# More table lookups by one-hot matmul over all four stages, with a shorter product ring, a new reduction and transpose schedule, and paced gathers

A Trainium2 kernel in raw Bass, reviewed for correctness before it was run.

## The reference

~~~python
import numpy as np
import jax
import jax.numpy as jnp
def _softmax(x, axis=-1):
    return jax.nn.softmax(x, axis=axis)
def _gelu(x):
    return jax.nn.gelu(x, approximate=True)
def _silu(x):
    return jax.nn.silu(x)
def _sigmoid(x):
    return jax.nn.sigmoid(x)
def _layernorm(x, axis=-1, eps=1e-05):
    m = jnp.mean(x, axis=axis, keepdims=True)
    v = jnp.var(x, axis=axis, keepdims=True)
    return (x - m) / jnp.sqrt(v + eps)
def _scatter_add(tgt, idx, src, axis=0):
    return tgt.at[idx].add(src)
def _segment_sum(src, seg, n):
    return jax.ops.segment_sum(src, seg, n)
kernel_name = 'mk_dlrm_tower_d1_rec_r8_ffe6a9'
def setup_inputs(seed: int=0):
    np.random.seed(seed)
    _w = jnp.asarray
    def _rec_inputs():
        import jax
        import jax.numpy as jnp
        _tk = jax.random.key(seed)
        dense_ctx = jax.random.normal(jax.random.fold_in(_tk, 190), (1024, 16), jnp.float32)
        ids = jnp.stack([jax.random.randint(jax.random.fold_in(_tk, 200 + f), (1024,), 0, v, jnp.int32) for f, v in enumerate([1250, 1250, 1000, 125000, 12500, 12500, 1250, 125000, 125000, 1000, 1000, 12500, 12500, 12500, 1000, 1000, 1000, 1000, 1250, 1000, 1000, 1250, 1250, 1000, 1000, 12500, 12500, 1000, 1250, 12500, 1000, 1250])], axis=1)
        tbl_0 = 0.05 * jax.random.normal(jax.random.fold_in(_tk, 500 + 0), (1250, 64), jnp.float32)
        tbl_1 = 0.05 * jax.random.normal(jax.random.fold_in(_tk, 500 + 1), (1250, 64), jnp.float32)
        tbl_2 = 0.05 * jax.random.normal(jax.random.fold_in(_tk, 500 + 2), (1000, 64), jnp.float32)
        tbl_3 = 0.05 * jax.random.normal(jax.random.fold_in(_tk, 500 + 3), (125000, 64), jnp.float32)
        tbl_4 = 0.05 * jax.random.normal(jax.random.fold_in(_tk, 500 + 4), (12500, 64), jnp.float32)
        tbl_5 = 0.05 * jax.random.normal(jax.random.fold_in(_tk, 500 + 5), (12500, 64), jnp.float32)
        tbl_6 = 0.05 * jax.random.normal(jax.random.fold_in(_tk, 500 + 6), (1250, 64), jnp.float32)
        tbl_7 = 0.05 * jax.random.normal(jax.random.fold_in(_tk, 500 + 7), (125000, 64), jnp.float32)
        tbl_8 = 0.05 * jax.random.normal(jax.random.fold_in(_tk, 500 + 8), (125000, 64), jnp.float32)
        tbl_9 = 0.05 * jax.random.normal(jax.random.fold_in(_tk, 500 + 9), (1000, 64), jnp.float32)
        tbl_10 = 0.05 * jax.random.normal(jax.random.fold_in(_tk, 500 + 10), (1000, 64), jnp.float32)
        tbl_11 = 0.05 * jax.random.normal(jax.random.fold_in(_tk, 500 + 11), (12500, 64), jnp.float32)
        tbl_12 = 0.05 * jax.random.normal(jax.random.fold_in(_tk, 500 + 12), (12500, 64), jnp.float32)
        tbl_13 = 0.05 * jax.random.normal(jax.random.fold_in(_tk, 500 + 13), (12500, 64), jnp.float32)
        tbl_14 = 0.05 * jax.random.normal(jax.random.fold_in(_tk, 500 + 14), (1000, 64), jnp.float32)
        tbl_15 = 0.05 * jax.random.normal(jax.random.fold_in(_tk, 500 + 15), (1000, 64), jnp.float32)
        tbl_16 = 0.05 * jax.random.normal(jax.random.fold_in(_tk, 500 + 16), (1000, 64), jnp.float32)
        tbl_17 = 0.05 * jax.random.normal(jax.random.fold_in(_tk, 500 + 17), (1000, 64), jnp.float32)
        tbl_18 = 0.05 * jax.random.normal(jax.random.fold_in(_tk, 500 + 18), (1250, 64), jnp.float32)
        tbl_19 = 0.05 * jax.random.normal(jax.random.fold_in(_tk, 500 + 19), (1000, 64), jnp.float32)
        tbl_20 = 0.05 * jax.random.normal(jax.random.fold_in(_tk, 500 + 20), (1000, 64), jnp.float32)
        tbl_21 = 0.05 * jax.random.normal(jax.random.fold_in(_tk, 500 + 21), (1250, 64), jnp.float32)
        tbl_22 = 0.05 * jax.random.normal(jax.random.fold_in(_tk, 500 + 22), (1250, 64), jnp.float32)
        tbl_23 = 0.05 * jax.random.normal(jax.random.fold_in(_tk, 500 + 23), (1000, 64), jnp.float32)
        tbl_24 = 0.05 * jax.random.normal(jax.random.fold_in(_tk, 500 + 24), (1000, 64), jnp.float32)
        tbl_25 = 0.05 * jax.random.normal(jax.random.fold_in(_tk, 500 + 25), (12500, 64), jnp.float32)
        tbl_26 = 0.05 * jax.random.normal(jax.random.fold_in(_tk, 500 + 26), (12500, 64), jnp.float32)
        tbl_27 = 0.05 * jax.random.normal(jax.random.fold_in(_tk, 500 + 27), (1000, 64), jnp.float32)
        tbl_28 = 0.05 * jax.random.normal(jax.random.fold_in(_tk, 500 + 28), (1250, 64), jnp.float32)
        tbl_29 = 0.05 * jax.random.normal(jax.random.fold_in(_tk, 500 + 29), (12500, 64), jnp.float32)
        tbl_30 = 0.05 * jax.random.normal(jax.random.fold_in(_tk, 500 + 30), (1000, 64), jnp.float32)
        tbl_31 = 0.05 * jax.random.normal(jax.random.fold_in(_tk, 500 + 31), (1250, 64), jnp.float32)
        _rk = jax.random.fold_in(_tk, 7)
        W_top1 = 0.0441942 * jax.random.normal(jax.random.fold_in(_tk, 801), (512, 512), jnp.float32)
        W_top2 = 0.0441942 * jax.random.normal(jax.random.fold_in(_tk, 802), (512, 256), jnp.float32)
        W_top3 = 0.0625 * jax.random.normal(jax.random.fold_in(_tk, 803), (256, 1), jnp.float32)
        b_top1 = jnp.zeros((512,), jnp.float32)
        b_top2 = jnp.zeros((256,), jnp.float32)
        return (dense_ctx, ids, tbl_0, tbl_1, tbl_2, tbl_3, tbl_4, tbl_5, tbl_6, tbl_7, tbl_8, tbl_9, tbl_10, tbl_11, tbl_12, tbl_13, tbl_14, tbl_15, tbl_16, tbl_17, tbl_18, tbl_19, tbl_20, tbl_21, tbl_22, tbl_23, tbl_24, tbl_25, tbl_26, tbl_27, tbl_28, tbl_29, tbl_30, tbl_31, W_top1, b_top1, W_top2, b_top2, W_top3)
    dense_ctx, ids, tbl_0, tbl_1, tbl_2, tbl_3, tbl_4, tbl_5, tbl_6, tbl_7, tbl_8, tbl_9, tbl_10, tbl_11, tbl_12, tbl_13, tbl_14, tbl_15, tbl_16, tbl_17, tbl_18, tbl_19, tbl_20, tbl_21, tbl_22, tbl_23, tbl_24, tbl_25, tbl_26, tbl_27, tbl_28, tbl_29, tbl_30, tbl_31, W_top1, b_top1, W_top2, b_top2, W_top3 = _rec_inputs()
    def _L0_rec_setup():
        import jax, jax.numpy as jnp
        import numpy as np
        BATCH = 256
        NUM_FIELDS = 32
        EMBED = 64
        NPAIRS = NUM_FIELDS * (NUM_FIELDS - 1) // 2
        ROW, COL = np.triu_indices(NUM_FIELDS, k=1)
        ROW = jnp.asarray(ROW)
        COL = jnp.asarray(COL)
        key = jax.random.key(seed)
        k1, k2 = jax.random.split(key)
        emb_inputs = jax.random.normal(k1, (BATCH, NUM_FIELDS, EMBED), dtype=jnp.float32)
        fan_in = NPAIRS * EMBED
        fan_out = EMBED * EMBED
        std = float(np.sqrt(2.0 / (fan_in + fan_out)))
        kernel = jax.random.normal(k2, (EMBED, NPAIRS, EMBED), dtype=jnp.float32) * std
        return {'emb_inputs': emb_inputs, 'kernel': kernel}
    _L0_rec_all = _L0_rec_setup()
    _L0_rec_in = {k: v for k, v in _L0_rec_all.items() if k in ('kernel',)}
    del _L0_rec_all
    return {'dense_ctx': dense_ctx, 'ids': ids, 'tbl_0': tbl_0, 'tbl_1': tbl_1, 'tbl_2': tbl_2, 'tbl_3': tbl_3, 'tbl_4': tbl_4, 'tbl_5': tbl_5, 'tbl_6': tbl_6, 'tbl_7': tbl_7, 'tbl_8': tbl_8, 'tbl_9': tbl_9, 'tbl_10': tbl_10, 'tbl_11': tbl_11, 'tbl_12': tbl_12, 'tbl_13': tbl_13, 'tbl_14': tbl_14, 'tbl_15': tbl_15, 'tbl_16': tbl_16, 'tbl_17': tbl_17, 'tbl_18': tbl_18, 'tbl_19': tbl_19, 'tbl_20': tbl_20, 'tbl_21': tbl_21, 'tbl_22': tbl_22, 'tbl_23': tbl_23, 'tbl_24': tbl_24, 'tbl_25': tbl_25, 'tbl_26': tbl_26, 'tbl_27': tbl_27, 'tbl_28': tbl_28, 'tbl_29': tbl_29, 'tbl_30': tbl_30, 'tbl_31': tbl_31, 'W_top1': W_top1, 'b_top1': b_top1, 'W_top2': W_top2, 'b_top2': b_top2, 'W_top3': W_top3, 'L0_rec_kernel': _L0_rec_in['kernel']}
def reference(dense_ctx, ids, tbl_0, tbl_1, tbl_2, tbl_3, tbl_4, tbl_5, tbl_6, tbl_7, tbl_8, tbl_9, tbl_10, tbl_11, tbl_12, tbl_13, tbl_14, tbl_15, tbl_16, tbl_17, tbl_18, tbl_19, tbl_20, tbl_21, tbl_22, tbl_23, tbl_24, tbl_25, tbl_26, tbl_27, tbl_28, tbl_29, tbl_30, tbl_31, W_top1, b_top1, W_top2, b_top2, W_top3, L0_rec_kernel):
    import jax
    import jax.numpy as jnp
    def _L0_rec_ref(emb_inputs, kernel):
        import jax, jax.numpy as jnp
        import numpy as np
        BATCH = 256
        NUM_FIELDS = 32
        EMBED = 64
        NPAIRS = NUM_FIELDS * (NUM_FIELDS - 1) // 2
        ROW, COL = np.triu_indices(NUM_FIELDS, k=1)
        ROW = jnp.asarray(ROW)
        COL = jnp.asarray(COL)
        p = emb_inputs[:, ROW]
        q = emb_inputs[:, COL]
        kp = jnp.einsum('bpj,ipj->bpi', p, kernel)
        outputs = jnp.sum(kp * q, axis=-1)
        return outputs[:, None, :]
    e = jnp.stack([tbl_0[ids[:, 0]], tbl_1[ids[:, 1]], tbl_2[ids[:, 2]], tbl_3[ids[:, 3]], tbl_4[ids[:, 4]], tbl_5[ids[:, 5]], tbl_6[ids[:, 6]], tbl_7[ids[:, 7]], tbl_8[ids[:, 8]], tbl_9[ids[:, 9]], tbl_10[ids[:, 10]], tbl_11[ids[:, 11]], tbl_12[ids[:, 12]], tbl_13[ids[:, 13]], tbl_14[ids[:, 14]], tbl_15[ids[:, 15]], tbl_16[ids[:, 16]], tbl_17[ids[:, 17]], tbl_18[ids[:, 18]], tbl_19[ids[:, 19]], tbl_20[ids[:, 20]], tbl_21[ids[:, 21]], tbl_22[ids[:, 22]], tbl_23[ids[:, 23]], tbl_24[ids[:, 24]], tbl_25[ids[:, 25]], tbl_26[ids[:, 26]], tbl_27[ids[:, 27]], tbl_28[ids[:, 28]], tbl_29[ids[:, 29]], tbl_30[ids[:, 30]], tbl_31[ids[:, 31]]], axis=1)
    z = _L0_rec_ref(e, L0_rec_kernel)
    z = z.reshape(z.shape[0], -1)
    h = jnp.concatenate([z, dense_ctx], axis=1)
    h = jnp.maximum(h @ W_top1 + b_top1, 0.0)
    h = jnp.maximum(h @ W_top2 + b_top2, 0.0)
    y = h @ W_top3
    return y
_drawn_inputs = setup_inputs
def setup_inputs(seed=0):
    import zlib
    import numpy as np
    out = dict(_drawn_inputs(seed))
    spreads = {'b_top1': (0.0, 0.1), 'b_top2': (0.0, 0.1)}
    factors = {'tbl_0': 8.0,
     'tbl_1': 8.0,
     'tbl_2': 8.0,
     'tbl_3': 8.0,
     'tbl_4': 8.0,
     'tbl_5': 8.0,
     'tbl_6': 8.0,
     'tbl_7': 8.0,
     'tbl_8': 8.0,
     'tbl_9': 8.0,
     'tbl_10': 8.0,
     'tbl_11': 8.0,
     'tbl_12': 8.0,
     'tbl_13': 8.0,
     'tbl_14': 8.0,
     'tbl_15': 8.0,
     'tbl_16': 8.0,
     'tbl_17': 8.0,
     'tbl_18': 8.0,
     'tbl_19': 8.0,
     'tbl_20': 8.0,
     'tbl_21': 8.0,
     'tbl_22': 8.0,
     'tbl_23': 8.0,
     'tbl_24': 8.0,
     'tbl_25': 8.0,
     'tbl_26': 8.0,
     'tbl_27': 8.0,
     'tbl_28': 8.0,
     'tbl_29': 8.0,
     'tbl_30': 8.0,
     'tbl_31': 8.0,
     'L0_rec_kernel': 8.0}
    for name, (base, spread) in spreads.items():
        noise = np.random.default_rng([zlib.crc32(name.encode()), seed]).standard_normal(out[name].shape)
        drawn = base * np.exp(spread * noise) if base else spread * noise
        out[name] = jnp.asarray(drawn.astype(out[name].dtype))
    for name, factor in factors.items():
        out[name] = (out[name] * factor).astype(out[name].dtype)
    return out
~~~

## The kernel before

This version passed the check below.

~~~python
import numpy as np
import concourse.bass as bass
import concourse.mybir as mybir
F32 = mybir.dt.float32
I32 = mybir.dt.int32
ALU = mybir.AluOpType
ACT = mybir.ActivationFunctionType
BATCH, FIELDS, EMBED, DENSE = 1024, 32, 64, 16
HID1, HID2 = 512, 256
P = 128
HALVES = 2
ROWS = BATCH // HALVES
BLOCKS = BATCH // P
GROUPS = FIELDS // 2
FOURS = FIELDS // 4
TILES = FIELDS * (FIELDS - 1) // 4
SLOTS = TILES // 2
FC = (2 * TILES + DENSE) // P
CHUNK_TILES = P // 2
N1, N2 = HID1 // P, HID2 // P
K_LOAD = 8
K_AHEAD = 3
KP_RING = 3
PROD_RING = 12
LAG = 4
RAW_RING = 4
WIDTH = 256
STAGES = (1, 1, 1, 1)
LAST = len(STAGES) - 1
STAGES_PER_HALF = ROWS // WIDTH
BATCH_UNITS = (5, 6, 5)
MIX0_ODD, GROUP_AT, MIX0_EVEN, MIX1_AT, MIX1_RING = 0, 1, 2 * GROUPS + 1, 2 * GROUPS + 2, 4
PLACES = MIX1_AT + MIX1_RING
def mixed_fields(m, i):
    if m % 2 == 0:
        return (4 * m, 4 * m + 3) if i == 0 else (4 * m + 1, 4 * m + 3)
    return (4 * m + 2, 4 * m + 1) if i == 0 else (4 * m + 2, 4 * m)
def slot_order():
    order = []
    for k in range(2, GROUPS):
        for a in range(2 * (k // 2)):
            order.append(((2 * a, (k, None)), (2 * a + 1, (k, None))))
        if k >= 5 and (k % 4 == 1 or k == GROUPS - 1):
            m = 2 * ((k - 5) // 4) if k < GROUPS - 1 else FOURS - 2
            order.append(((4 * m, (2 * m + 1, None)), (4 * m + 1, (0, m))))
            order.append(((4 * m + 4, (0, m + 1)), (4 * m + 5, (2 * m + 3, None))))
            if m % 4 == 2:
                order.append(((4 * m - 6, (1, m - 2)), (4 * m - 1, (1, m - 1))))
                order.append(((4 * m + 2, (1, m)), (4 * m + 7, (1, m + 1))))
    return order
SLOT = slot_order()
assert len(SLOT) == SLOTS
assert all(a[0] % 2 == 0 and b[0] % 2 == 1 for a, b in SLOT)
def partners(tile):
    factor, m = tile[1]
    return (2 * factor, 2 * factor + 1) if m is None else mixed_fields(m, factor)
TILE = [tile for slot in SLOT for tile in slot]
assert len({frozenset((tile[0], f)) for tile in TILE for f in partners(tile)}) == 2 * TILES
def group_place(st, k):
    return GROUP_AT + GROUPS * (st % 2) + k
def mixed_place(i, m):
    if i == 0:
        return MIX0_ODD if m % 2 else MIX0_EVEN
    return MIX1_AT + m % MIX1_RING
def factor_place(st, tile):
    factor, m = tile[1]
    return group_place(st, factor) if m is None else mixed_place(factor, m)
def groups_of(tile):
    owner, (factor, m) = tile
    return [owner // 2, factor] if m is None else [owner // 2, 2 * m, 2 * m + 1]
LOOKUP = (0, 2, 4)
SMALL, SMALL_C = 1000, 8
HOT_UNITS = 2 * SMALL_C * WIDTH // (2 * ROWS)
DENSE_AT = 24
UNIT_SLOTS = ROWS // WIDTH
UNIT = [(st, s) for st in range(len(STAGES)) for s in range(0, SLOTS, UNIT_SLOTS)]
UNITS = len(UNIT)
CHUNK_UNITS = CHUNK_TILES // (2 * UNIT_SLOTS)
def unit_slots(u):
    return range(UNIT[u][1], UNIT[u][1] + UNIT_SLOTS)
def unit_at(st, s):
    return (st * SLOTS + s) // UNIT_SLOTS
def batches():
    out = []
    for st in range(len(STAGES)):
        for c in range(0, SLOTS // UNIT_SLOTS, CHUNK_UNITS):
            first, end = c, min(c + CHUNK_UNITS, SLOTS // UNIT_SLOTS)
            for n in BATCH_UNITS:
                out.append((st, unit_at(st, 0) + first, min(n, end - first)))
                first += out[-1][2]
            assert first == end
    return out
BATCHES = batches()
BATCH_OF = [b for b, (st, u, n) in enumerate(BATCHES) for i in range(n)]
def batch_tiles(b):
    st, first, n = BATCHES[b]
    return [(2 * s + q, u, i, q) for u in range(first, first + n) for i, s in enumerate(unit_slots(u))
            for q in range(2)]
def summed_behind(b):
    st, first, n = BATCHES[b + 1]
    return first + min(LAG, n) - 1
def chunk_end(st, c):
    t = min((c + 1) * CHUNK_TILES, TILES) - 1
    return BATCH_OF[unit_at(st, t // 2)]
def mix_unit(st, m):
    k = min(2 * m + 2, GROUPS - 1)
    return unit_at(st, next(s for s in range(SLOTS) if SLOT[s][0][1] == (k, None))) + 2
def mixed_free(st, m):
    places = [mixed_place(i, m) for i in range(2)]
    before = [u for u in range(mix_unit(st, m)) for s in unit_slots(u) for tile in SLOT[s]
              if tile[1][1] is not None and mixed_place(*tile[1]) in places]
    return max(before) + 1 if before else 0
def gather_order():
    gathers, events = [], []
    for st, n in enumerate(STAGES):
        for k in range(0, GROUPS, n):
            first = len(gathers)
            if st or k not in LOOKUP:
                gathers += [(g, st) for g in range(k, k + n)]
            events.append((st, k, n, range(first, len(gathers))))
    return gathers, events
GATHER, EVENT = gather_order()
EVENT_OF = [e for e, (st, k, n, raws) in enumerate(EVENT) for r in raws]
def lookup_of(e):
    st, k, n, raws = EVENT[e]
    return LOOKUP.index(k) if st == 0 and k in LOOKUP else None
def group_event(st, k):
    return next(e for e, (s, first, n, raws) in enumerate(EVENT) if s == st and first <= k < first + n)
TRANSPOSE_AT = [0, 0, 0, 1, 2, 3, 7, 9, 13, 16, 20, 23, 28, 31, 36, 41, 43, 47, 52, 57, 61, 62, 66, 71, 74, 77, 82,
                87, 90, 93, 98, 103, 105, 109, 114, 119, 123, 124, 128, 133, 136, 139, 144, 149, 152, 155, 160, 165,
                167, 171, 176, 181, 185, 186, 190, 195, 198, 201, 206, 211, 214, 217, 222, 227]
assert len(TRANSPOSE_AT) == len(EVENT)
assert all(TRANSPOSE_AT[group_event(UNIT[u][0], g)] <= u
           for u in range(UNITS) for s in unit_slots(u) for tile in SLOT[s] for g in groups_of(tile))
def events_at(u):
    return [e for e in range(len(EVENT)) if TRANSPOSE_AT[e] == u]
def fours_at(u):
    return [m for m in range(FOURS) if mix_unit(UNIT[u][0], m) == u]
def feature_place(t, n):
    c, i = divmod(t, CHUNK_TILES)
    return c, 32 * (i % 4) + 2 * (i // 4) + n
def dense_row(n):
    used = 2 * (TILES - (FC - 1) * CHUNK_TILES) // 4
    return 32 * (n // (32 - used)) + used + n % (32 - used)
def pairwise_tower(nc, dense, ids, hot_ids, row_no, small, tables, kd, ident_in, sel_in, w1, b1, w2, b2, w3, out):
    from contextlib import ExitStack
    ctx = ExitStack()
    with ctx:
        def sb(name, shape, dt=F32):
            return ctx.enter_context(nc.sbuf_tensor(name, shape, dt))
        def sem(name):
            return ctx.enter_context(nc.semaphore(name))
        ids_sb = sb("ids_sb", [P, BLOCKS, FIELDS], I32)
        raw = sb("raw", [P, RAW_RING, 2, 2, EMBED])
        pair = sb("pair", [P, PLACES, WIDTH])
        k_sb = sb("k_sb", [P, SLOTS, P])
        prod = sb("prod", [P, PROD_RING, 2, ROWS])
        z_sb = sb("z_sb", [P, FC, BATCH])
        w3_sb = sb("w3_sb", [P, N2, 32])
        hot_ids_sb = sb("hot_ids_sb", [P, len(LOOKUP), 2 * WIDTH], I32)
        row_sb = sb("row_sb", [P, SMALL_C])
        b1_sb = sb("b1_sb", [P, N1])
        b2_sb = sb("b2_sb", [P, N2])
        ident = sb("ident", [P, P])
        ones_sel = sb("ones_sel", [P, 64])
        T_SLOTS = len(LOOKUP) * 2 * SMALL_C * EMBED // P
        table_sb = k_sb[:, SLOTS - T_SLOTS:SLOTS, :].rearrange("p a n -> p (a n)").rearrange(
            "p (i n c e) -> p i n c e", i=len(LOOKUP), n=2, c=SMALL_C)
        def hot(i, c):
            return prod[:, HOT_UNITS * i + c // 2, c % 2, :]
        W_SLOTS = (FC * HID1 + N1 * HID2) // P
        w1_sb = k_sb[:, 0:FC * N1, :].rearrange("p (c a) n -> p c (a n)", c=FC)
        w2_sb = k_sb[:, FC * N1:W_SLOTS, :].rearrange("p (c a) n -> p c (a n)", c=N1)
        h1_sb = prod[:, 0:4, :, :].rearrange("p (h a) b n -> p h (a b) n", h=HALVES)
        h2_sb = prod[:, 4:6, :, :]
        y_sb = prod[:, 6, 0, :]
        kp = [ctx.enter_context(nc.psum_tensor(f"kp{i}", [P, 2, ROWS], F32)) for i in range(KP_RING)]
        z_ps = ctx.enter_context(nc.psum_tensor("z_ps", [P, WIDTH], F32))
        tr_ps = ctx.enter_context(nc.psum_tensor("tr_ps", [P, ROWS], F32))
        K_LOADS = [(j, min(j + K_LOAD, SLOTS)) for j in range(0, SLOTS, K_LOAD)]
        ids_in = sem("ids_in")
        ids_rest_in = sem("ids_rest_in")
        consts_in = sem("consts_in")
        row_no_in = sem("row_no_in")
        hot_ids_in = [sem(f"hot_ids_in{i}") for i in range(len(LOOKUP))]
        table_in = [sem(f"table_in{i}") for i in range(len(LOOKUP))]
        hot_ready = sem("hot_ready")
        raw_in = [sem(f"raw_in{i}") for i in range(RAW_RING)]
        k_in = [sem(f"k_in{j}") for j in range(len(K_LOADS))]
        weights_in = sem("weights_in")
        dense_in = sem("dense_in")
        transposed = sem("transposed")
        evacuated = sem("evacuated")
        mixed_copied = sem("mixed_copied")
        mixed_in = [sem(f"mixed_in{i}") for i in range(MIX1_RING)]
        kp_done = sem("kp_done")
        prod_done = sem("prod_done")
        reduced = sem("reduced")
        z_out = sem("z_out")
        z_last = sem("z_last")
        mlp_done = sem("mlp_done")
        mlp_out = sem("mlp_out")
        y_stored = sem("y_stored")
        MLP = [(1, h, n) for h in range(HALVES) for n in range(N1)]
        MLP += [(2, h, n) for h in range(HALVES) for n in range(N2)] + [(3, 0, 0)]
        def mlp_at(layer, h, n):
            return MLP.index((layer, h, n))
        def mixed_use(st, m):
            return st * (FOURS // MIX1_RING) + m // MIX1_RING
        block = ctx.enter_context(nc.Block())
        @block.sync
        def _(sp):
            def load_k(j):
                first, end = K_LOADS[j]
                sp.dma_start(k_sb[:, first:end, :], kd[:, first:end, :]).then_inc(k_in[j], 16)
            def mix_across(st, m):
                sp.wait_ge(evacuated, group_event(st, 2 * m) + 1)
                if mixed_free(st, m):
                    sp.wait_ge(prod_done, mixed_free(st, m))
                low, high = slice(0, 64), slice(64, 128)
                to, of = (low, high) if m % 2 == 0 else (high, low)
                sp.dma_start(pair[to, mixed_place(1, m), :], pair[of, group_place(st, 2 * m), :]).then_inc(mixed_in[m % MIX1_RING], 16)
            def load_hot_ids(i):
                sp.dma_start(hot_ids_sb[:, i, :],
                             hot_ids[i:i + 1, :].broadcast_to([P, 2 * WIDTH])).then_inc(hot_ids_in[i], 16)
            def load_tables(i):
                sp.dma_start(table_sb[:, i, :, :, :], small[:, i, :, :, :]).then_inc(table_in[i], 16)
            load_hot_ids(0)
            sp.dma_start(row_sb[:, :], row_no).then_inc(row_no_in, 16)
            load_tables(0)
            load_hot_ids(1)
            load_tables(1)
            load_k(0)
            load_hot_ids(2)
            load_tables(2)
            for j in range(1, K_AHEAD):
                load_k(j)
            for u in range(UNITS):
                st, s = UNIT[u]
                for m in fours_at(u):
                    mix_across(st, m)
                if u == DENSE_AT:
                    sp.wait_ge(kp_done, u + 1)
                    sp.dma_start(z_sb[:, FC - 1, :], dense).then_inc(dense_in, 16)
                j = s // K_LOAD
                if st == 0 and s % K_LOAD == 0 and j + K_AHEAD < len(K_LOADS):
                    sp.wait_ge(kp_done, u + 1)
                    load_k(j + K_AHEAD)
                if st == LAST and s == W_SLOTS:
                    sp.wait_ge(kp_done, u)
                    sp.dma_start(w1_sb, w1).then_inc(weights_in, 16)
                    sp.dma_start(w2_sb, w2).then_inc(weights_in, 16)
                    sp.dma_start(w3_sb[:, :, :], w3).then_inc(weights_in, 16)
                    sp.dma_start(b1_sb[:, :], b1).then_inc(weights_in, 16)
                    sp.dma_start(b2_sb[:, :], b2).then_inc(weights_in, 16)
        @block.gpsimd
        def _(pool):
            pool.wait_ge(ids_in, 16)
            for r, (g, b) in enumerate(GATHER):
                if b and not GATHER[r - 1][1]:
                    pool.wait_ge(ids_rest_in, 16)
                if r >= RAW_RING and EVENT_OF[r - RAW_RING] != (EVENT_OF[r - RAW_RING - 1] if r > RAW_RING else None):
                    pool.wait_ge(transposed, EVENT_OF[r - RAW_RING] + 1)
                for i in range(2):
                    for n in range(2):
                        f = 2 * g + n
                        nc.gpsimd.indirect_dma_start(
                            raw[:, r % RAW_RING, i, n, :], None, tables[f],
                            bass.IndirectOffsetOnAxis(ap=ids_sb[:, 2 * b + i, f:f + 1], axis=0),
                        ).then_inc(raw_in[r % RAW_RING], 16)
        @block.scalar
        def _(act):
            act.dma_start(ids_sb[:, 0:WIDTH // P, :], ids[:, 0:WIDTH // P, :]).then_inc(ids_in, 16)
            act.dma_start(ident[:, :], ident_in).then_inc(consts_in, 16)
            act.dma_start(ones_sel[:, :], sel_in).then_inc(consts_in, 16)
            act.dma_start(ids_sb[:, WIDTH // P:, :], ids[:, WIDTH // P:, :]).then_inc(ids_rest_in, 16)
            def evacuate(e):
                st, k, n, raws = EVENT[e]
                if st >= 2 and k == 0:
                    act.wait_ge(prod_done, unit_at(st - 1, 0))
                act.wait_ge(transposed, e + 1)
                nc.scalar.activation(pair[:, group_place(st, k):group_place(st, k) + n, :],
                                     tr_ps[:, 0:n * WIDTH].rearrange("p (n w) -> p n w", n=n),
                                     ACT.Copy).then_inc(evacuated, 1)
            def mix_copies(st, m):
                act.wait_ge(evacuated, group_event(st, 2 * m + 1) + 1)
                if mixed_free(st, m):
                    act.wait_ge(prod_done, mixed_free(st, m))
                a, b = mixed_place(0, m), mixed_place(1, m)
                k = group_place(st, 2 * m)
                one, both = (slice(0, 64), slice(64, 128)) if m % 2 == 0 else (slice(64, 128), slice(0, 64))
                nc.scalar.activation(pair[one, a, :], pair[one, k, :], ACT.Copy).then_inc(mixed_copied, 1)
                nc.scalar.activation(pair[both, a:b + 1:b - a, :],
                                     pair[both, k + 1:k + 2, :].broadcast_to([64, 2, WIDTH]),
                                     ACT.Copy).then_inc(mixed_copied, 1)
            def features_out(st, c):
                act.wait_ge(reduced, chunk_end(st, c) + 1)
                nc.scalar.activation(z_sb[:, c, st * WIDTH:(st + 1) * WIDTH], z_ps[:, :], ACT.Copy).then_inc(z_out, 1)
            for u in range(UNITS):
                st, s = UNIT[u]
                for c in range(FC - 1):
                    if u == summed_behind(chunk_end(st, c)) + 1:
                        features_out(st, c)
                for e in events_at(u):
                    evacuate(e)
                for m in fours_at(u):
                    mix_copies(st, m)
            act.wait_ge(weights_in, 5 * 16)
            for i in range(len(MLP)):
                layer, h, n = MLP[i]
                src = kp[(UNITS + i) % KP_RING]
                act.wait_ge(mlp_done, i + 1)
                if i == 0:
                    act.wait_ge(reduced, len(BATCHES))
                if layer == 1:
                    nc.scalar.activation(h1_sb[:, h, n, :], src[:, 0, :], ACT.Relu,
                                         bias=b1_sb[:, n:n + 1]).then_inc(mlp_out, 1)
                elif layer == 2:
                    nc.scalar.activation(h2_sb[:, h, n, :], src[:, 0, :], ACT.Relu,
                                         bias=b2_sb[:, n:n + 1]).then_inc(mlp_out, 1)
                else:
                    nc.scalar.activation(y_sb[0:64, :], src[0:64, 0, :], ACT.Copy).then_inc(mlp_out, 1)
            act.wait_ge(mlp_out, len(MLP))
            act.dma_start(out, y_sb[0:64:32, :]).then_inc(y_stored, 16)
            act.wait_ge(y_stored, 16)
        @block.vector
        def _(dve):
            def add_dense(st):
                dve.wait_ge(reduced, chunk_end(st, FC - 1) + 1)
                dve.wait_ge(dense_in, 16)
                last = z_sb[:, FC - 1, st * WIDTH:(st + 1) * WIDTH]
                nc.vector.tensor_tensor(last, z_ps[:, :], last, ALU.add).then_inc(z_last, 1)
            def wait_factors(st, tiles):
                for owner, (k, m) in tiles:
                    if m is None:
                        dve.wait_ge(evacuated, group_event(st, k) + 1)
                    else:
                        dve.wait_ge(mixed_copied, 2 * (st * FOURS + m + 1))
                        if k == 1:
                            dve.wait_ge(mixed_in[m % MIX1_RING], 16 * (mixed_use(st, m) + 1))
            dve.wait_ge(row_no_in, 16)
            for i in range(len(LOOKUP)):
                dve.wait_ge(hot_ids_in[i], 16)
                for c in range(SMALL_C):
                    nc.vector.tensor_scalar(hot(i, c), hot_ids_sb[:, i, :], row_sb[:, c:c + 1], None,
                                            ALU.is_equal).then_inc(hot_ready, 1)
            for u in range(UNITS):
                st, s = UNIT[u]
                if u < PROD_RING and u % HOT_UNITS == 0:
                    dve.wait_ge(transposed, group_event(0, LOOKUP[u // HOT_UNITS]) + 1)
                if st and u == summed_behind(chunk_end(st - 1, FC - 1)) + 1:
                    add_dense(st - 1)
                if u >= PROD_RING and BATCH_OF[u - PROD_RING] != BATCH_OF[u - PROD_RING - 1]:
                    dve.wait_ge(reduced, BATCH_OF[u - PROD_RING] + 1)
                tiles = [tile for x in unit_slots(u) for tile in SLOT[x]]
                if len({factor_place(st, tile) for tile in tiles}) == 1:
                    wait_factors(st, tiles[:1])
                    place = factor_place(st, tiles[0])
                    dve.wait_ge(kp_done, u + 1)
                    nc.vector.tensor_tensor(
                        prod[:, u % PROD_RING, :, :].rearrange("p q (i n) -> p (q i) n", i=UNIT_SLOTS),
                        kp[u % KP_RING][:, :, :].rearrange("p q (i n) -> p (q i) n", i=UNIT_SLOTS),
                        pair[:, place:place + 1, :].broadcast_to([P, 2 * UNIT_SLOTS, WIDTH]),
                        ALU.mult).then_inc(prod_done, 1)
                else:
                    wait_factors(st, tiles)
                    dve.wait_ge(kp_done, u + 1)
                    for i in range(UNIT_SLOTS):
                        a, b = [factor_place(st, tile) for tile in tiles[2 * i:2 * i + 2]]
                        last = nc.vector.tensor_tensor(prod[:, u % PROD_RING, :, i * WIDTH:(i + 1) * WIDTH],
                                                       kp[u % KP_RING][:, :, i * WIDTH:(i + 1) * WIDTH],
                                                       pair[:, a:b + 1:b - a, :], ALU.mult)
                    last.then_inc(prod_done, 1)
            add_dense(LAST)
        @block.tensor
        def _(pe):
            pe.wait_ge(consts_in, 2 * 16)
            def transpose_event(e):
                st, k, n, raws = EVENT[e]
                if e:
                    pe.wait_ge(evacuated, e)
                lookup = lookup_of(e)
                if lookup is not None:
                    pe.wait_ge(table_in[lookup], 16)
                    for c in range(SMALL_C):
                        pe.wait_ge(hot_ready, SMALL_C * lookup + c + 1)
                        for i in range(2):
                            last = nc.tensor.matmul(tr_ps[64 * i:64 * i + 64, 0:WIDTH], table_sb[:, lookup, i, c, :],
                                                    hot(lookup, c)[:, i * WIDTH:(i + 1) * WIDTH],
                                                    start=(c == 0), stop=(c == SMALL_C - 1), skip_group_check=True)
                for r in raws:
                    g, b = GATHER[r]
                    pe.wait_ge(raw_in[r % RAW_RING], (r // RAW_RING + 1) * 4 * 16)
                    for i in range(2):
                        to = (g - k) * WIDTH + i * P
                        last = nc.tensor.transpose(tr_ps[:, to:to + P],
                                                   raw[:, r % RAW_RING, i, :, :].rearrange("p a n -> p (a n)"),
                                                   ident[:, :])
                last.then_inc(transposed, 1)
            def products(u):
                st, s = UNIT[u]
                if u >= KP_RING:
                    pe.wait_ge(prod_done, u - KP_RING + 1)
                for i, x in enumerate(unit_slots(u)):
                    if st == 0 and x % K_LOAD == 0:
                        pe.wait_ge(k_in[x // K_LOAD], 16)
                    for q in range(2):
                        owner = SLOT[x][q][0]
                        rows = slice(64 * q, 64 * q + 64)
                        pe.wait_ge(evacuated, group_event(st, owner // 2) + 1)
                        last = nc.tensor.matmul(kp[u % KP_RING][:, q, i * WIDTH:(i + 1) * WIDTH], k_sb[rows, x, :],
                                                pair[rows, group_place(st, owner // 2), :],
                                                start=True, stop=True)
                last.then_inc(kp_done, 1)
            def reductions(b):
                st, first, n = BATCHES[b]
                tiles = batch_tiles(b)
                c = tiles[0][0] // CHUNK_TILES
                if tiles[0][0] == 0 and st:
                    pe.wait_ge(z_last, st)
                elif tiles[0][0] and tiles[0][0] % CHUNK_TILES == 0:
                    pe.wait_ge(z_out, st * (FC - 1) + c)
                pe.wait_ge(prod_done, first + n)
                for t, u, i, q in tiles:
                    g = t % 4
                    col = 2 * ((t % CHUNK_TILES) // 4)
                    last = nc.tensor.matmul(z_ps[32 * g:32 * g + 32, :], ones_sel[:, 30 - col:62 - col],
                                            prod[:, u % PROD_RING, q, i * WIDTH:(i + 1) * WIDTH],
                                            start=(t % CHUNK_TILES < 4),
                                            stop=(t % CHUNK_TILES >= CHUNK_TILES - 4 or t >= TILES - 4),
                                            skip_group_check=True)
                last.then_inc(reduced, 1)
            def mlp_step(i):
                layer, h, n = MLP[i]
                after = (h + 1) * STAGES_PER_HALF
                if i < KP_RING:
                    pe.wait_ge(prod_done, UNITS + i - KP_RING + 1)
                else:
                    pe.wait_ge(mlp_out, i - KP_RING + 1)
                dst = kp[(UNITS + i) % KP_RING]
                if layer == 1:
                    for c in range(FC):
                        if c < FC - 1:
                            pe.wait_ge(z_out, (after - 1) * (FC - 1) + c + 1)
                        else:
                            pe.wait_ge(z_last, after)
                        last = nc.tensor.matmul(dst[:, 0, :], w1_sb[:, c, n * P:(n + 1) * P],
                                                z_sb[:, c, h * ROWS:(h + 1) * ROWS],
                                                start=(c == 0), stop=(c == FC - 1))
                elif layer == 2:
                    for c in range(N1):
                        pe.wait_ge(mlp_out, mlp_at(1, h, c) + 1)
                        last = nc.tensor.matmul(dst[:, 0, :], w2_sb[:, c, n * P:(n + 1) * P], h1_sb[:, h, c, :],
                                                start=(c == 0), stop=(c == N1 - 1))
                else:
                    for c in range(N2):
                        for half in range(HALVES):
                            pe.wait_ge(mlp_out, mlp_at(2, half, c) + 1)
                            last = nc.tensor.matmul(dst[32 * half:32 * half + 32, 0, :], w3_sb[:, c, :],
                                                    h2_sb[:, half, c, :], start=(c == 0), stop=(c == N2 - 1),
                                                    skip_group_check=True)
                last.then_inc(mlp_done, 1)
            for u in range(UNITS):
                for e in events_at(u):
                    transpose_event(e)
                products(u)
                b = BATCH_OF[u]
                if b and u == summed_behind(b - 1):
                    reductions(b - 1)
            pe.wait_ge(weights_in, 5 * 16)
            mlp_step(0)
            reductions(len(BATCHES) - 1)
            for i in range(1, len(MLP)):
                mlp_step(i)
def kernel(**inputs):
    import numpy as _np
    import concourse.bacc as _bacc
    from concourse import mybir as _mybir
    from concourse.bass_utils import run_bass_kernel_spmd as _run
    tables = [_np.asarray(inputs[f"tbl_{f}"]) for f in range(FIELDS)]
    small = [f for f in range(FIELDS) if tables[f].shape[0] == SMALL][:2 * len(LOOKUP)]
    others = [f for f in range(FIELDS) if f not in small]
    field_at = [small.pop(0) if i // 2 in LOOKUP else others.pop(0) for i in range(FIELDS)]
    tables = [tables[f] for f in field_at]
    small = _np.zeros((2 * len(LOOKUP), P * SMALL_C, EMBED), _np.float32)
    for i in range(len(LOOKUP)):
        for n in range(2):
            small[2 * i + n, 0:SMALL] = tables[2 * LOOKUP[i] + n]
    small = small.reshape(len(LOOKUP), 2, P, SMALL_C, EMBED).transpose(2, 0, 1, 3, 4)
    pair_no = {}
    for r in range(FIELDS):
        for c in range(r + 1, FIELDS):
            pair_no[(r, c)] = len(pair_no)
    pairs = len(pair_no)
    kin = _np.asarray(inputs["L0_rec_kernel"])
    k_order = _np.zeros((SLOTS, 2, 2), _np.int64)
    w1_rows = _np.zeros((FC, P), _np.int64)
    for s in range(SLOTS):
        for q in range(2):
            owner = SLOT[s][q][0]
            for n, partner in enumerate(partners(SLOT[s][q])):
                first, second = field_at[owner], field_at[partner]
                p = pair_no[(min(first, second), max(first, second))]
                k_order[s, owner % 2, n] = p if first < second else pairs + p
                w1_rows[feature_place(2 * s + q, n)] = p
    dense = _np.asarray(inputs["dense_ctx"])
    dense_rows = _np.zeros((P, BATCH), dense.dtype)
    for n in range(DENSE):
        w1_rows[FC - 1, dense_row(n)] = pairs + n
        dense_rows[dense_row(n)] = dense[:, n]
    kt = _np.concatenate([kin.transpose(2, 1, 0), kin], axis=1)
    kt = kt[:, k_order.reshape(-1), :].reshape(EMBED, SLOTS, 2, 2, EMBED)
    kd = kt.transpose(2, 0, 1, 3, 4).reshape(P, SLOTS, P)
    w1 = _np.asarray(inputs["W_top1"])[w1_rows.reshape(-1)].reshape(FC, P, HID1).transpose(1, 0, 2)
    w2 = _np.asarray(inputs["W_top2"]).reshape(N1, P, HID2).transpose(1, 0, 2)
    w3 = _np.zeros((P, N2, 32), _np.float32)
    w3[:, :, 0] = _np.asarray(inputs["W_top3"]).reshape(N2, P).transpose(1, 0)
    b1 = _np.asarray(inputs["b_top1"]).reshape(N1, P).transpose(1, 0)
    b2 = _np.asarray(inputs["b_top2"]).reshape(N2, P).transpose(1, 0)
    ids_in = _np.asarray(inputs["ids"])[:, field_at]
    ids = ids_in.reshape(BLOCKS, P, FIELDS).transpose(1, 0, 2)
    hot_ids = _np.stack([ids_in[0:WIDTH, 2 * k:2 * k + 2].transpose(1, 0).reshape(-1) for k in LOOKUP])
    row_no = _np.arange(P * SMALL_C, dtype=_np.float32).reshape(P, SMALL_C)
    sel = _np.zeros((P, 64), _np.float32)
    sel[0:64, 30] = 1.0
    sel[64:128, 31] = 1.0
    arrays = {"dense": dense_rows, "ids": ids, "hot_ids": hot_ids, "row_no": row_no, "small": small, "ident": _np.eye(P, dtype=_np.float32), "sel": sel}
    for f in range(FIELDS):
        arrays[f"tbl_{f}"] = tables[f]
    arrays.update(kd=kd, w1=w1, b1=b1, w2=w2, b2=b2, w3=w3)
    nc = _bacc.Bacc("TRN2", target_bir_lowering=False, num_devices=1)
    feed, ap = {}, {}
    for name, a in arrays.items():
        a = _np.ascontiguousarray(a)
        feed[f"in_{name}"] = a
        ap[name] = nc.dram_tensor(f"in_{name}", a.shape, _mybir.dt.from_np(a.dtype), kind="ExternalInput").ap()
    out = nc.dram_tensor("out_y", (HALVES, ROWS), _mybir.dt.float32, kind="ExternalOutput").ap()
    pairwise_tower(nc, ap["dense"], ap["ids"], ap["hot_ids"], ap["row_no"], ap["small"], [ap[f"tbl_{f}"] for f in range(FIELDS)], ap["kd"],
                   ap["ident"], ap["sel"], ap["w1"], ap["b1"], ap["w2"], ap["b2"], ap["w3"], out)
    r = _run(nc, [feed], core_ids=[0])
    return r.results[0]["out_y"].reshape(BATCH, 1)
~~~

## The change

With the change, ten of the 64 group loads, up from three, run as one-hot matmuls instead of indirect gathers. Four run at the start of stage 0 and two in each later stage, and the later ones use a resident copy of two table pairs. Their one-hot masks are made by the Vector engine between product units into a buffer of their own, paid for by cutting the product ring from 12 to 8 units and reducing in batches of four units. The Pool engine spaces out its gather bursts with short memsets, and the transpose schedule is retimed to suit.

~~~diff
--- before.py
+++ after.py
@@ -20,16 +20,16 @@
 N1, N2 = HID1 // P, HID2 // P
 K_LOAD = 8
 K_AHEAD = 3
 KP_RING = 3
-PROD_RING = 12
-LAG = 4
+PROD_RING = 8
+LAG = 3
 RAW_RING = 4
 WIDTH = 256
 STAGES = (1, 1, 1, 1)
 LAST = len(STAGES) - 1
 STAGES_PER_HALF = ROWS // WIDTH
-BATCH_UNITS = (5, 6, 5)
+BATCH_UNITS = (4, 4, 4, 4)
 MIX0_ODD, GROUP_AT, MIX0_EVEN, MIX1_AT, MIX1_RING = 0, 1, 2 * GROUPS + 1, 2 * GROUPS + 2, 4
 PLACES = MIX1_AT + MIX1_RING
 def mixed_fields(m, i):
     if m % 2 == 0:
@@ -67,11 +67,16 @@
     return group_place(st, factor) if m is None else mixed_place(factor, m)
 def groups_of(tile):
     owner, (factor, m) = tile
     return [owner // 2, factor] if m is None else [owner // 2, 2 * m, 2 * m + 1]
-LOOKUP = (0, 2, 4)
+LOOKUP = ((0, 0), (0, 2), (0, 4), (0, 6), (1, 2), (1, 6), (2, 2), (2, 6), (3, 2), (3, 6))
+EARLY = 4
+SMALL_GROUPS = tuple(k for st, k in LOOKUP[:EARLY])
+LATE_GROUPS = tuple(k for st, k in LOOKUP[EARLY:EARLY + 2])
+assert all(LOOKUP[i][1] == LATE_GROUPS[i % 2] for i in range(EARLY, len(LOOKUP)))
 SMALL, SMALL_C = 1000, 8
 HOT_UNITS = 2 * SMALL_C * WIDTH // (2 * ROWS)
+BURST, REST, REST_COLS = 4, 4, 576
 DENSE_AT = 24
 UNIT_SLOTS = ROWS // WIDTH
 UNIT = [(st, s) for st in range(len(STAGES)) for s in range(0, SLOTS, UNIT_SLOTS)]
 UNITS = len(UNIT)
@@ -114,25 +119,33 @@
     gathers, events = [], []
     for st, n in enumerate(STAGES):
         for k in range(0, GROUPS, n):
             first = len(gathers)
-            if st or k not in LOOKUP:
+            if (st, k) not in LOOKUP:
                 gathers += [(g, st) for g in range(k, k + n)]
             events.append((st, k, n, range(first, len(gathers))))
     return gathers, events
 GATHER, EVENT = gather_order()
 EVENT_OF = [e for e, (st, k, n, raws) in enumerate(EVENT) for r in raws]
 def lookup_of(e):
     st, k, n, raws = EVENT[e]
-    return LOOKUP.index(k) if st == 0 and k in LOOKUP else None
+    return LOOKUP.index((st, k)) if (st, k) in LOOKUP else None
 def group_event(st, k):
     return next(e for e, (s, first, n, raws) in enumerate(EVENT) if s == st and first <= k < first + n)
-TRANSPOSE_AT = [0, 0, 0, 1, 2, 3, 7, 9, 13, 16, 20, 23, 28, 31, 36, 41, 43, 47, 52, 57, 61, 62, 66, 71, 74, 77, 82,
-                87, 90, 93, 98, 103, 105, 109, 114, 119, 123, 124, 128, 133, 136, 139, 144, 149, 152, 155, 160, 165,
-                167, 171, 176, 181, 185, 186, 190, 195, 198, 201, 206, 211, 214, 217, 222, 227]
+TRANSPOSE_AT = [0, 0, 0, 1, 2, 4, 7, 10, 11, 17, 23, 27, 31, 39, 43, 47, 51, 55, 62, 63, 64, 66, 69, 72, 73, 79, 85,
+                89, 93, 101, 105, 109, 113, 117, 124, 125, 126, 128, 131, 134, 135, 141, 147, 151, 155, 163, 167,
+                171, 175, 179, 186, 187, 188, 190, 193, 196, 197, 203, 209, 213, 217, 225, 229, 233]
 assert len(TRANSPOSE_AT) == len(EVENT)
 assert all(TRANSPOSE_AT[group_event(UNIT[u][0], g)] <= u
            for u in range(UNITS) for s in unit_slots(u) for tile in SLOT[s] for g in groups_of(tile))
+def look_event(i):
+    return group_event(*LOOKUP[i])
+def hot_units(i):
+    end = TRANSPOSE_AT[look_event(i)] - 1
+    first = max(end - 2 * SMALL_C, TRANSPOSE_AT[look_event(i - 1)] + 1)
+    return [first + c * (end - first) // SMALL_C for c in range(SMALL_C)]
+def hots_behind(u):
+    return [(i, c) for i in range(EARLY, len(LOOKUP)) for c, at in enumerate(hot_units(i)) if at == u]
 def events_at(u):
     return [e for e in range(len(EVENT)) if TRANSPOSE_AT[e] == u]
 def fours_at(u):
     return [m for m in range(FOURS) if mix_unit(UNIT[u][0], m) == u]
@@ -156,19 +169,28 @@
         k_sb = sb("k_sb", [P, SLOTS, P])
         prod = sb("prod", [P, PROD_RING, 2, ROWS])
         z_sb = sb("z_sb", [P, FC, BATCH])
         w3_sb = sb("w3_sb", [P, N2, 32])
-        hot_ids_sb = sb("hot_ids_sb", [P, len(LOOKUP), 2 * WIDTH], I32)
+        hot_ids_sb = sb("hot_ids_sb", [P, EARLY, 2 * WIDTH], I32)
+        hot_sb = sb("hot_sb", [P, SMALL_C, 2 * WIDTH])
+        late_table_sb = sb("late_table_sb", [P, len(LATE_GROUPS), 2, SMALL_C, EMBED])
+        rest_sb = sb("rest_sb", [P, REST_COLS])
         row_sb = sb("row_sb", [P, SMALL_C])
         b1_sb = sb("b1_sb", [P, N1])
         b2_sb = sb("b2_sb", [P, N2])
         ident = sb("ident", [P, P])
         ones_sel = sb("ones_sel", [P, 64])
-        T_SLOTS = len(LOOKUP) * 2 * SMALL_C * EMBED // P
-        table_sb = k_sb[:, SLOTS - T_SLOTS:SLOTS, :].rearrange("p a n -> p (a n)").rearrange(
-            "p (i n c e) -> p i n c e", i=len(LOOKUP), n=2, c=SMALL_C)
+        T_SLOTS = EARLY * 2 * SMALL_C * EMBED // P
+        early_table_sb = k_sb[:, SLOTS - T_SLOTS:SLOTS, :].rearrange("p a n -> p (a n)").rearrange(
+            "p (i n c e) -> p i n c e", i=EARLY, n=2, c=SMALL_C)
+        def table(i, n, c):
+            return early_table_sb[:, i, n, c, :] if i < EARLY else late_table_sb[:, i % 2, n, c, :]
         def hot(i, c):
-            return prod[:, HOT_UNITS * i + c // 2, c % 2, :]
+            if i < 2:
+                return prod[:, HOT_UNITS * i + c // 2, c % 2, :]
+            if i == 3:
+                return z_sb[:, c // 2, c % 2 * ROWS:(c % 2 + 1) * ROWS]
+            return hot_sb[:, c, :]
         W_SLOTS = (FC * HID1 + N1 * HID2) // P
         w1_sb = k_sb[:, 0:FC * N1, :].rearrange("p (c a) n -> p c (a n)", c=FC)
         w2_sb = k_sb[:, FC * N1:W_SLOTS, :].rearrange("p (c a) n -> p c (a n)", c=N1)
         h1_sb = prod[:, 0:4, :, :].rearrange("p (h a) b n -> p h (a b) n", h=HALVES)
@@ -181,10 +203,12 @@
         ids_in = sem("ids_in")
         ids_rest_in = sem("ids_rest_in")
         consts_in = sem("consts_in")
         row_no_in = sem("row_no_in")
-        hot_ids_in = [sem(f"hot_ids_in{i}") for i in range(len(LOOKUP))]
-        table_in = [sem(f"table_in{i}") for i in range(len(LOOKUP))]
+        hot_ids_in = [sem(f"hot_ids_in{i}") for i in range(EARLY)]
+        table_in = [sem(f"table_in{i}") for i in range(EARLY)]
+        late_tables_in = sem("late_tables_in")
+        rested = sem("rested")
         hot_ready = sem("hot_ready")
         raw_in = [sem(f"raw_in{i}") for i in range(RAW_RING)]
         k_in = [sem(f"k_in{j}") for j in range(len(K_LOADS))]
         weights_in = sem("weights_in")
@@ -220,29 +244,40 @@
                 low, high = slice(0, 64), slice(64, 128)
                 to, of = (low, high) if m % 2 == 0 else (high, low)
                 sp.dma_start(pair[to, mixed_place(1, m), :], pair[of, group_place(st, 2 * m), :]).then_inc(mixed_in[m % MIX1_RING], 16)
             def load_hot_ids(i):
-                sp.dma_start(hot_ids_sb[:, i, :],
-                             hot_ids[i:i + 1, :].broadcast_to([P, 2 * WIDTH])).then_inc(hot_ids_in[i], 16)
+                sp.dma_start(hot_ids_sb[:, i % EARLY, :],
+                             hot_ids[i:i + 1, :].broadcast_to([P, 2 * WIDTH])).then_inc(hot_ids_in[i % EARLY], 16)
             def load_tables(i):
-                sp.dma_start(table_sb[:, i, :, :, :], small[:, i, :, :, :]).then_inc(table_in[i], 16)
+                sp.dma_start(early_table_sb[:, i, :, :, :], small[:, i, :, :, :]).then_inc(table_in[i], 16)
             load_hot_ids(0)
             sp.dma_start(row_sb[:, :], row_no).then_inc(row_no_in, 16)
             load_tables(0)
             load_hot_ids(1)
             load_tables(1)
             load_k(0)
             load_hot_ids(2)
             load_tables(2)
-            for j in range(1, K_AHEAD):
+            load_k(1)
+            load_hot_ids(3)
+            load_tables(3)
+            for j in range(2, K_AHEAD):
                 load_k(j)
             for u in range(UNITS):
                 st, s = UNIT[u]
                 for m in fours_at(u):
                     mix_across(st, m)
+                for i in range(EARLY, len(LOOKUP)):
+                    if u == hot_units(i)[0] - 6:
+                        sp.wait_ge(hot_ready, SMALL_C * (i - EARLY + 1))
+                        sp.wait_ge(kp_done, u + 1)
+                        load_hot_ids(i)
                 if u == DENSE_AT:
                     sp.wait_ge(kp_done, u + 1)
                     sp.dma_start(z_sb[:, FC - 1, :], dense).then_inc(dense_in, 16)
+                    for n, k in enumerate(LATE_GROUPS):
+                        sp.dma_start(late_table_sb[:, n, :, :, :],
+                                     small[:, SMALL_GROUPS.index(k), :, :, :]).then_inc(late_tables_in, 16)
                 j = s // K_LOAD
                 if st == 0 and s % K_LOAD == 0 and j + K_AHEAD < len(K_LOADS):
                     sp.wait_ge(kp_done, u + 1)
                     load_k(j + K_AHEAD)
@@ -254,8 +289,12 @@
                     sp.dma_start(b1_sb[:, :], b1).then_inc(weights_in, 16)
                     sp.dma_start(b2_sb[:, :], b2).then_inc(weights_in, 16)
         @block.gpsimd
         def _(pool):
+            def rest(n):
+                for i in range(REST):
+                    pool.wait_ge(rested, REST * n + i)
+                    nc.gpsimd.memset(rest_sb[:, :], 0.0).then_inc(rested, 1)
             pool.wait_ge(ids_in, 16)
             for r, (g, b) in enumerate(GATHER):
                 if b and not GATHER[r - 1][1]:
                     pool.wait_ge(ids_rest_in, 16)
@@ -267,8 +306,11 @@
                         nc.gpsimd.indirect_dma_start(
                             raw[:, r % RAW_RING, i, n, :], None, tables[f],
                             bass.IndirectOffsetOnAxis(ap=ids_sb[:, 2 * b + i, f:f + 1], axis=0),
                         ).then_inc(raw_in[r % RAW_RING], 16)
+                        done = 4 * r + 2 * i + n + 1
+                        if done % BURST == 0 and done < 4 * len(GATHER):
+                            rest(done // BURST - 1)
         @block.scalar
         def _(act):
             act.dma_start(ids_sb[:, 0:WIDTH // P, :], ids[:, 0:WIDTH // P, :]).then_inc(ids_in, 16)
             act.dma_start(ident[:, :], ident_in).then_inc(consts_in, 16)
@@ -337,18 +379,23 @@
                     else:
                         dve.wait_ge(mixed_copied, 2 * (st * FOURS + m + 1))
                         if k == 1:
                             dve.wait_ge(mixed_in[m % MIX1_RING], 16 * (mixed_use(st, m) + 1))
+            def make_hot(i, c):
+                if c == 0:
+                    dve.wait_ge(hot_ids_in[i % EARLY], (i // EARLY + 1) * 16)
+                    if i >= EARLY:
+                        dve.wait_ge(transposed, look_event(i - 1 if i > EARLY else 2) + 1)
+                nc.vector.tensor_scalar(hot(i, c), hot_ids_sb[:, i % EARLY, :], row_sb[:, c:c + 1], None,
+                                        ALU.is_equal).then_inc(hot_ready, 1)
             dve.wait_ge(row_no_in, 16)
-            for i in range(len(LOOKUP)):
-                dve.wait_ge(hot_ids_in[i], 16)
+            for i in range(EARLY):
                 for c in range(SMALL_C):
-                    nc.vector.tensor_scalar(hot(i, c), hot_ids_sb[:, i, :], row_sb[:, c:c + 1], None,
-                                            ALU.is_equal).then_inc(hot_ready, 1)
+                    make_hot(i, c)
             for u in range(UNITS):
                 st, s = UNIT[u]
                 if u < PROD_RING and u % HOT_UNITS == 0:
-                    dve.wait_ge(transposed, group_event(0, LOOKUP[u // HOT_UNITS]) + 1)
+                    dve.wait_ge(transposed, look_event(u // HOT_UNITS) + 1)
                 if st and u == summed_behind(chunk_end(st - 1, FC - 1)) + 1:
                     add_dense(st - 1)
                 if u >= PROD_RING and BATCH_OF[u - PROD_RING] != BATCH_OF[u - PROD_RING - 1]:
                     dve.wait_ge(reduced, BATCH_OF[u - PROD_RING] + 1)
@@ -370,8 +417,10 @@
                         last = nc.vector.tensor_tensor(prod[:, u % PROD_RING, :, i * WIDTH:(i + 1) * WIDTH],
                                                        kp[u % KP_RING][:, :, i * WIDTH:(i + 1) * WIDTH],
                                                        pair[:, a:b + 1:b - a, :], ALU.mult)
                     last.then_inc(prod_done, 1)
+                for i, c in hots_behind(u):
+                    make_hot(i, c)
             add_dense(LAST)
         @block.tensor
         def _(pe):
             pe.wait_ge(consts_in, 2 * 16)
@@ -380,13 +429,16 @@
                 if e:
                     pe.wait_ge(evacuated, e)
                 lookup = lookup_of(e)
                 if lookup is not None:
-                    pe.wait_ge(table_in[lookup], 16)
+                    if lookup < EARLY:
+                        pe.wait_ge(table_in[lookup], 16)
+                    else:
+                        pe.wait_ge(late_tables_in, len(LATE_GROUPS) * 16)
                     for c in range(SMALL_C):
                         pe.wait_ge(hot_ready, SMALL_C * lookup + c + 1)
                         for i in range(2):
-                            last = nc.tensor.matmul(tr_ps[64 * i:64 * i + 64, 0:WIDTH], table_sb[:, lookup, i, c, :],
+                            last = nc.tensor.matmul(tr_ps[64 * i:64 * i + 64, 0:WIDTH], table(lookup, i, c),
                                                     hot(lookup, c)[:, i * WIDTH:(i + 1) * WIDTH],
                                                     start=(c == 0), stop=(c == SMALL_C - 1), skip_group_check=True)
                 for r in raws:
                     g, b = GATHER[r]
@@ -477,17 +529,17 @@
     import concourse.bacc as _bacc
     from concourse import mybir as _mybir
     from concourse.bass_utils import run_bass_kernel_spmd as _run
     tables = [_np.asarray(inputs[f"tbl_{f}"]) for f in range(FIELDS)]
-    small = [f for f in range(FIELDS) if tables[f].shape[0] == SMALL][:2 * len(LOOKUP)]
+    small = [f for f in range(FIELDS) if tables[f].shape[0] == SMALL][:2 * EARLY]
     others = [f for f in range(FIELDS) if f not in small]
-    field_at = [small.pop(0) if i // 2 in LOOKUP else others.pop(0) for i in range(FIELDS)]
+    field_at = [small.pop(0) if i // 2 in SMALL_GROUPS else others.pop(0) for i in range(FIELDS)]
     tables = [tables[f] for f in field_at]
-    small = _np.zeros((2 * len(LOOKUP), P * SMALL_C, EMBED), _np.float32)
-    for i in range(len(LOOKUP)):
+    small = _np.zeros((2 * EARLY, P * SMALL_C, EMBED), _np.float32)
+    for i in range(EARLY):
         for n in range(2):
-            small[2 * i + n, 0:SMALL] = tables[2 * LOOKUP[i] + n]
-    small = small.reshape(len(LOOKUP), 2, P, SMALL_C, EMBED).transpose(2, 0, 1, 3, 4)
+            small[2 * i + n, 0:SMALL] = tables[2 * SMALL_GROUPS[i] + n]
+    small = small.reshape(EARLY, 2, P, SMALL_C, EMBED).transpose(2, 0, 1, 3, 4)
     pair_no = {}
     for r in range(FIELDS):
         for c in range(r + 1, FIELDS):
             pair_no[(r, c)] = len(pair_no)
@@ -518,9 +570,10 @@
     b1 = _np.asarray(inputs["b_top1"]).reshape(N1, P).transpose(1, 0)
     b2 = _np.asarray(inputs["b_top2"]).reshape(N2, P).transpose(1, 0)
     ids_in = _np.asarray(inputs["ids"])[:, field_at]
     ids = ids_in.reshape(BLOCKS, P, FIELDS).transpose(1, 0, 2)
-    hot_ids = _np.stack([ids_in[0:WIDTH, 2 * k:2 * k + 2].transpose(1, 0).reshape(-1) for k in LOOKUP])
+    hot_ids = _np.stack([ids_in[st * WIDTH:(st + 1) * WIDTH, 2 * k:2 * k + 2].transpose(1, 0).reshape(-1)
+                         for st, k in LOOKUP])
     row_no = _np.arange(P * SMALL_C, dtype=_np.float32).reshape(P, SMALL_C)
     sel = _np.zeros((P, 64), _np.float32)
     sel[0:64, 30] = 1.0
     sel[64:128, 31] = 1.0
~~~

## The check

The check is the build for the chip, then a run in the instruction-level simulator with its race detector on. The run must end, and the outputs must be finite and agree with the reference within bounds. The ways it can end:

A. it passes
B. a data race: two accesses to the same memory (SBUF, PSUM or DRAM) that nothing orders, a PSUM bank conflict among them
C. a semaphore race: a wait that different increments can meet, or an increment or clear that is not ordered with a wait and can change what the wait sees
D. deadlock or hang: instructions wait on each other for ever, whether the build finds the cycle, the simulator stops, or the run times out
E. NaN or inf turns up in an output or on the way
F. wrong values: finite, but they differ from the reference by more than the check allows
G. a read of memory that was never written or still holds another tile's data, or an access out of bounds
H. the build refuses the kernel: no space, an operand or instruction that the hardware rules do not allow, or a check of the builder such as low-precision accumulation
I. the chip stops the program with an error

## The review, before the run

**Space.** The SBUF tensors sum to about 192,824 bytes per partition: `k_sb` 63,488, `pair` 38,912, `prod` 32,768, `z_sb` and `hot_sb` 16,384 each, `hot_ids_sb` and `late_table_sb` 8,192 each, `rest_sb` 2,304, the rest small. The Trainium skill's SBUF page gives about 208 KiB usable, so this fits. PSUM is unchanged.

**Schedule.** `TRANSPOSE_AT` has 64 entries and never decreases. In stage 0, groups 2 to 7 are first used at units 0, 1, 2, 4, 7 and 10, and their events stand at 0, 1, 2, 4, 7 and 10. The tight later entries also meet the assert: event 18 at 62, 22 at 69, 29 at 101, 54 at 193, 61 at 225.

**Early masks.** Lookups 0 and 1 fill `prod` units 0–3 and 4–7. The products at u = 0 and 4 wait for `transposed` ≥ 1 and ≥ 3. Lookup 3 borrows all of `z_sb` and is read at unit 7. The dense DMA waits for `kp_done` ≥ 25, and the first `features_out` for `reduced` ≥ 4 at ACT iteration 19, so both come after that read.

**Early tables.** `T_SLOTS` is 32, so the tables lie in `k_sb` slots 92–123. The first overlapping load is `load_k(11)`, issued behind `kp_done` ≥ 33, long after event 6.

**`hot_sb`.** It serves lookup 2 and lookups 4 to 9. `make_hot(4, 0)` waits for event 4, and each later lookup waits for its predecessor's event. Mask units are 45–59 for lookup 4 (read at 62) and 63–67 for lookup 5 (read at 69). Stages 2 and 3 repeat this at 107–121, 125–129, 169–183 and 187–191. The order is ascending, so PE's `SMALL_C * lookup + c + 1` counts the right increment.

**`hot_ids_sb`.** Slot i % 4 is reloaded only after `hot_ready` ≥ 8(i−3), when lookup i−4's masks are all made. The semaphore counts 16, 32, 48 match `(i // EARLY + 1) * 16`. The previous DMA has always been waited for, so two DMAs never share a semaphore in flight. SP issues each load six units ahead (39, 57, 101, 119, 163, 181).

**Least trusted: the short ring.** For a full batch starting at f, PE reduces at iteration f+6. That needs `prod_done` ≥ f+4, and `products(f+6)` already needs f+4. DVE first needs the result at f+8, so no cycle forms.

The two-unit batch 60–61 is the odd case. Batch 14 reduces at 61 and is needed by DVE unit 64. Batch 15 reduces at 64 and is needed at 68. `add_dense(0)` runs at DVE unit 65, before PE's `reductions(16)` at 68 waits for `z_last`.

Lookup 5 at PE iteration 69 needs DVE only through unit 67, whose products PE has finished. Feature copies come at ACT iterations 19, 35 and 51, one iteration behind the reductions and three ahead of the next chunk's first.

**Pool.** `rest(r)` follows each gather group, and its memsets wait for `rested` 4r+i, exactly the number already issued. The first wait is for 0 and passes at once. The last gather has no rest. The 54 gathers keep `raw_in` and `transposed` consistent, because lookup events carry an empty `raws` range.

**Late tables.** They have their own buffer, and PE waits for the full 32 of two DMAs. `i % 2` selects group 2 or 6, as `LATE_GROUPS` does.

**Host side.** Thirteen tables have 1000 rows and eight are needed. `field_at` consumes all eight. `hot_ids` slices the batch rows of its own stage in the column order the matmul expects. Padding rows are zero and masks hold only 0 or 1, so the numerics match the earlier lookups.

**Tail.** `h1_sb`, `h2_sb` and `y_sb` use `prod` units 0–6, inside eight. ACT first waits for `reduced` ≥ 64.

**PSUM.** Each lookup's accumulation in `tr_ps` is contiguous on PE, starts with c == 0 and follows the previous evacuation. This satisfies the accumulation rule on the Trainium skill's PSUM page.

Chances: A 89%, B 3%, C 1%, D 3%, E 0.5%, F 1.5%, G 0.5%, H 1%, I 0.5%.

Forecast: A

## The result

The version passed the check.

## An earlier try

An earlier version of this change failed with a data race:

~~~text
RaceCondition: Single-core race (core 0)
WRITE(rest_sb) without proper synchronization with prior op WRITE(rest_sb) which is Pool instruction #9, but this WRITE is only synchronized with Pool instructions through #4.
Prior Instruction I-227 :  PL Memset out=[dt.float32@rest_sb_set:[[576, 128], [1, 576]]] mode=Const constant=0  update:S[rested]++1
Current Instruction I-228 :  PL Memset out=[dt.float32@rest_sb_set:[[576, 128], [1, 576]]] mode=Const constant=0  update:S[rested]++1
~~~

From that version to this one:

~~~diff
--- before.py
+++ after.py
@@ -290,8 +290,9 @@
                     sp.dma_start(b2_sb[:, :], b2).then_inc(weights_in, 16)
         @block.gpsimd
         def _(pool):
-            def rest():
+            def rest(n):
                 for i in range(REST):
+                    pool.wait_ge(rested, REST * n + i)
                     nc.gpsimd.memset(rest_sb[:, :], 0.0).then_inc(rested, 1)
             pool.wait_ge(ids_in, 16)
             for r, (g, b) in enumerate(GATHER):
@@ -306,8 +307,9 @@
                             raw[:, r % RAW_RING, i, n, :], None, tables[f],
                             bass.IndirectOffsetOnAxis(ap=ids_sb[:, 2 * b + i, f:f + 1], axis=0),
                         ).then_inc(raw_in[r % RAW_RING], 16)
-                        if r < len(GATHER) - 1 and (2 * i + n + 1) % BURST == 0:
-                            rest()
+                        done = 4 * r + 2 * i + n + 1
+                        if done % BURST == 0 and done < 4 * len(GATHER):
+                            rest(done // BURST - 1)
         @block.scalar
         def _(act):
             act.dma_start(ids_sb[:, 0:WIDTH // P, :], ids[:, 0:WIDTH // P, :]).then_inc(ids_in, 16)
~~~

## Which parts matter

Each of these was run through the same check:

- the change without its part at lines 271 to 374 (from `@block.scalar`) of the kernel before: was refused by the build ("IndexError: list index out of range /   line 581, in kernel: pairwise_tower(nc, ap["dense"], ap["ids"], ap["hot_ids"], ap["row_no"], ap["small"], [ap[f"tbl_{f}"] for f in range(FIELDS)], ap["kd"], /   line 365, in pairwise_tower: @block.vector")

## Why

**The Pool memsets.** This is the one place where a run shows an ordering failure. In the earlier try `rest()` issued its memsets with nothing between them, and the detector reported "WRITE(rest_sb) without proper synchronization with prior op WRITE(rest_sb)". Both writes are on Pool, both write zeros, and no code shown reads `rest_sb`. It was still a race, because issue order on Pool did not count as synchronization.

The cure is `pool.wait_ge(rested, REST * n + i)`. With `BURST` 4, `done` reaches a multiple of four only at i = 1, n = 1 of a gather, so `rest` is called with r. Before memset i of call r, 4r + i memsets have been issued, and the wait asks for all of them. One more would make a memset wait for itself. A wait for `REST * n` alone would leave the memsets inside a call unordered again (neither was run).

The same diff rewrote the condition around the call. With `BURST` 4 it fires at the same places: after every gather but the last of 54. The wait is therefore what changed the outcome.

**Masks in `hot_sb`.** Lookups 2 and 4 to 9 share one buffer. From lookup 4 on, `make_hot` waits for `transposed` past the previous user's event before its first write. PE waits for `hot_ready` at `SMALL_C * lookup + c + 1`, which is right only because DVE makes the masks in ascending order.

Placement matters too. Lookup 5 is read at PE unit 69, and `end = TRANSPOSE_AT[look_event(i)] - 1` puts its last mask behind DVE unit 67. Behind unit 69 it would hang: DVE would first need `kp_done` 70 from `products(69)`, which PE runs after the event that waits for that mask (not run).

**Id slots.** SP reloads slot i % 4 only after `hot_ready` ≥ 8(i − 3), when lookup i − 4 has all its masks. DVE waits for 16, 32 and, on slots 0 and 1, 48 on that slot's semaphore. SP's wait for `kp_done` ≥ u + 1 beside it also implies those masks are made, because PE waited for them at an event before an earlier unit. Some such order is needed, or the DMA could overwrite ids still being compared (not run).

**Borrowed `prod`, `z_sb` and `k_sb`.** Lookups 0 and 1 fill the eight `prod` units, and the products at u = 0 and 4 wait for `transposed` 1 and 3. Lookup 3 uses `z_sb` until PE unit 7. The dense DMA waits for `kp_done` 25 and the first feature copy for `reduced` 4, both later on PE. The early tables lie in slots 92 to 123, and `load_k(11)`, the first load to touch them, waits for `kp_done` 33.

**The short ring.** A full batch starting at f, followed by another full one, is reduced at PE iteration f + 6. DVE needs the result at unit f + 8, when `prod_done` has reached f + 8. `products(u)` needs u − 2, so PE could still go as far as iteration f + 10. That leaves four units to spare. At the first stage boundary, batch 15 is reduced at PE 64, `add_dense(0)` runs at DVE 65, and `reductions(16)` waits for `z_last` at PE 68.

**What the evidence does not settle.** The run without the part from `@block.scalar` stopped with an IndexError. By reading, the old loop over `len(LOOKUP)` = 10 indexes `hot_ids_in`, which now has four entries. It shows that the declarations and the DVE loop must change together, and tests no ordering. No run removed any mask, id-slot or ring wait, so those explanations rest on the code and on the pass.

## On a chip

The simulator pass does not show whether the Pool memsets pace the gathers usefully on a chip; no timing was shown. The Trainium skill's page "SBUF — State Buffer" says that GpSimd and certain Vector instructions lock each other out of a shared port pair, and that this can starve descriptor generation for DMAs issued from GpSimd, so the added mask making could shift the pacing. That bears on speed: the ordering rests on the semaphores in the code.

## The review in hindsight

The forecast was right. The step that carried most weight is "its memsets wait for `rested` 4r+i, exactly the number already issued": the earlier try failed for want of exactly that wait, and the review counted it correctly.

The mask units, the reload counts of 16, 32 and 48 and the batch 14 to 16 timing also hold when recounted.

"Least trusted: the short ring" pointed away from the place where the earlier try failed. The paragraph ends in "so no cycle forms" without giving the margin. `products(u)` needs `prod_done` of u − 2, so PE can reach f + 10 while DVE waits at f + 8, and the reduction at f + 6 has four units to spare.

## What to carry to other kernels

When filler or pacing instructions are added, treat their scratch buffer like any other: repeated Pool writes to the same bytes needed a completion wait between them here, even though nobody reads the data. Check that each such wait asks for exactly the number of increments already issued. When a list that drives several engines grows while a resource list stays short, look at every loop over it: here the unchanged loop failed at build with an IndexError.
